# A change to a kernel

A Trainium2 kernel in Tile for eight cores. Each change is traced through the code before it is run; then its result is given, and at the end why.

## The reference

~~~python
import numpy as np
import jax
import jax.numpy as jnp
def _softmax(x, axis=-1):
    return jax.nn.softmax(x, axis=axis)
def _gelu(x):
    return jax.nn.gelu(x, approximate=True)
def _silu(x):
    return jax.nn.silu(x)
def _sigmoid(x):
    return jax.nn.sigmoid(x)
def _layernorm(x, axis=-1, eps=1e-5):
    m = jnp.mean(x, axis=axis, keepdims=True)
    v = jnp.var(x, axis=axis, keepdims=True)
    return (x - m) / jnp.sqrt(v + eps)
def _scatter_add(tgt, idx, src, axis=0):
    return tgt.at[idx].add(src)
def _segment_sum(src, seg, n):
    return jax.ops.segment_sum(src, seg, n)
kernel_name = 'mk_rec_standalone_d1_rec_c916c6'
def setup_float32(seed: int = 0):
    np.random.seed(seed)
    _w = jnp.asarray
    def _rec_inputs():
        import jax
        import jax.numpy as jnp
        _rk = jax.random.key(0)
        r_embedded_features = -0.000611745 + 1.00059 * jax.random.normal(jax.random.fold_in(_rk, 1), (1024, 39, 16), jnp.float32)
        return r_embedded_features
    r_embedded_features = _rec_inputs()
    def _L0_rec_setup():
        import jax, jax.numpy as jnp
        import numpy as np
        B, F0, D = (4096, 39, 16)
        CIN = [128, 128, 128]
        def _cin_layer(X0, Xi, W, b):
            H = W.shape[0]
            F0_, Fi = (X0.shape[1], Xi.shape[1])
            Wr = W.reshape(H, F0_, Fi)
            return jnp.einsum('hjk,bjd,bkd->bhd', Wr, X0, Xi) + b[None, :, None]
        key = jax.random.key(0)
        ks = jax.random.split(key, 4)
        x = jax.random.normal(ks[0], (B, F0, D), dtype=jnp.float32)
        fields = [F0] + CIN
        inp = {'embedded_features': x}
        for i in range(len(CIN)):
            cin = F0 * fields[i]
            cout = fields[i + 1]
            kw = jax.random.fold_in(ks[1], i)
            inp[f'W{i}'] = jax.random.normal(kw, (cout, cin), dtype=jnp.float32) / np.sqrt(cin)
            inp[f'b{i}'] = jnp.zeros((cout,), dtype=jnp.float32)
        return inp
    _L0_rec_all = _L0_rec_setup()
    _L0_rec_in = {k: v for k, v in _L0_rec_all.items() if k in ('W0', 'b0', 'W1', 'b1', 'W2', 'b2', )}
    del _L0_rec_all
    return {
        "r_embedded_features": r_embedded_features,
        "L0_rec_W0": _L0_rec_in["W0"],
        "L0_rec_b0": _L0_rec_in["b0"],
        "L0_rec_W1": _L0_rec_in["W1"],
        "L0_rec_b1": _L0_rec_in["b1"],
        "L0_rec_W2": _L0_rec_in["W2"],
        "L0_rec_b2": _L0_rec_in["b2"],
    }
def reference_float32(r_embedded_features, L0_rec_W0, L0_rec_b0, L0_rec_W1, L0_rec_b1, L0_rec_W2, L0_rec_b2):
    import jax
    import jax.numpy as jnp
    def _L0_rec_ref(embedded_features, W0, b0, W1, b1, W2, b2):
        import jax, jax.numpy as jnp
        import numpy as np
        B, F0, D = (4096, 39, 16)
        CIN = [128, 128, 128]
        def _cin_layer(X0, Xi, W, b):
            H = W.shape[0]
            F0_, Fi = (X0.shape[1], Xi.shape[1])
            Wr = W.reshape(H, F0_, Fi)
            return jnp.einsum('hjk,bjd,bkd->bhd', Wr, X0, Xi) + b[None, :, None]
        X0 = embedded_features
        Ws = [(W0, b0), (W1, b1), (W2, b2)]
        Xi = X0
        res = []
        for W, b in Ws:
            Xi = _cin_layer(X0, Xi, W, b)
            res.append(Xi.sum(axis=2))
        return jnp.concatenate(res, axis=1)
    y = _L0_rec_ref(r_embedded_features, L0_rec_W0, L0_rec_b0, L0_rec_W1, L0_rec_b1, L0_rec_W2, L0_rec_b2)
    return y
_drawn_inputs = setup_float32
def setup_float32(seed=0):
    import zlib
    import numpy as np
    out = dict(_drawn_inputs(seed))
    spreads = {'L0_rec_b0': (0.0, 0.1), 'L0_rec_b1': (0.0, 0.1), 'L0_rec_b2': (0.0, 0.1)}
    factors = {}
    for name, (base, spread) in spreads.items():
        noise = np.random.default_rng([zlib.crc32(name.encode()), seed]).standard_normal(out[name].shape)
        drawn = base * np.exp(spread * noise) if base else spread * noise
        out[name] = jnp.asarray(drawn.astype(out[name].dtype))
    for name, factor in factors.items():
        out[name] = (out[name] * factor).astype(out[name].dtype)
    return out
def setup_inputs():
    return {k: jnp.asarray(v).astype(jnp.bfloat16) for k, v in setup_float32(0).items()}
def reference(**inputs):
    out = reference_float32(**{k: v.astype(jnp.float32) for k, v in inputs.items()})
    return jax.tree.map(lambda v: v.astype(jnp.bfloat16), out)
~~~

## The kernel

This version passes the check below.

~~~python
from contextlib import ExitStack
import concourse.bass as bass
from concourse import mybir
from concourse.masks import make_identity
BF = mybir.dt.bfloat16
F32 = mybir.dt.float32
ACTF = mybir.ActivationFunctionType
MULT = mybir.AluOpType.mult
ADD = mybir.AluOpType.add
ET = mybir.EngineType
AXX = mybir.AxisListType.X
F = 39
D = 16
H = 128
P = 128
NB = [16, 32, 32, 32, 16]
NC = len(NB)
B0 = [sum(NB[:c]) for c in range(NC)]
BL = B0[-1]
XR = 59
def input_shard_spec():
    return {"r_embedded_features": (("core_a", "core_b", "hbm"), None, None),
            "L0_rec_W2": (("core_a", "core_b", "hbm"), None)}
def view(ap, dims, off=0, parts=None, p0=0):
    p = ap.ap[0]
    return bass.AP(ap.tensor, ap.offset + p0 * p[0] + off, [[p[0], parts or p[1]]] + [list(x) for x in dims])
def kernel(tc, ins, outs):
    nc = tc.nc
    x0 = ins["r_embedded_features"]
    w0, w1, w2 = (ins["L0_rec_W%d" % i] for i in range(3))
    b0, b1, b2 = (ins["L0_rec_b%d" % i] for i in range(3))
    out = outs[0]
    with (
        tc.tile_pool(name="const", bufs=1) as cst,
        tc.tile_pool(name="zp", bufs=4) as zp,
        tc.tile_pool(name="bp", bufs=2) as bp,
        tc.tile_pool(name="ps", bufs=2, space=bass.MemoryType.PSUM) as ps,
        tc.tile_pool(name="ps1", bufs=1, space=bass.MemoryType.PSUM) as ps1,
        tc.tile_pool(name="dr", bufs=1, space=bass.MemoryType.DRAM) as dr,
        ExitStack() as ms,
    ):
        ms.enter_context(tc.manual_schedule(engines={ET.PE, ET.DVE, ET.Activation, ET.SP, ET.Pool}))
        def ctile(shape, dt, name):
            return cst.tile(shape, dt, name=name)
        wb = ctile([P, 58, F], BF, "wb")
        w1n = bp.tile([P, F * H], BF, name="w1n", tag="wn", bufs=1)
        bb = ctile([P, 3], BF, "bb")
        w0v = w0[:, :].rearrange("h (j k) -> h j k", j=F)
        def load_w1(a, b):
            nc.sync.dma_start(out=w1n[:, a * H:b * H], in_=w1[:, a * H:b * H])
        xt0 = ctile([P, 256], BF, "xt0")
        xs = dr.tile([XR, 2048], BF, name="xs")
        x0v = x0[:, :, :].rearrange("b j d -> j b d")
        def load_x(dst, r0, r1, ba, bb_):
            nc.sync.dma_start(out=dst[r0:r1, ba * D:bb_ * D].rearrange("p (b d) -> p b d", d=D),
                              in_=x0v[r0 % F:r0 % F + r1 - r0, ba:bb_, :])
        nc.vector.memset(xt0[64:P, :], 0.0)
        load_x(xt0, 0, F, 0, NB[0])
        load_x(xt0, F, 64, 0, NB[0])
        nc.sync.dma_start(out=wb[:, 0:F, :], in_=w0v)
        nc.sync.dma_start(out=wb[:, F:58, :], in_=w0v[:, 0:58 - F, :])
        load_w1(36, 39)
        load_w1(0, 4)
        e1_ = B0[2]
        load_x(xs, 0, F, 0, e1_)
        load_x(xs, F, XR, NB[0], e1_)
        ident = ctile([P, P], BF, "ident")
        make_identity(nc, ident[:])
        load_w1(4, 12)
        for i, b in enumerate((b0, b1, b2)):
            nc.sync.dma_start(out=bb[:, i:i + 1], in_=b[:].unsqueeze(1))
        b1x = ctile([P, H], BF, "b1x")
        b2w = ctile([P, H], BF, "b2w")
        def load_bx(t, bias):
            v = bias[:]
            nc.sync.dma_start(out=t[:], in_=bass.AP(v.tensor, v.offset, [[0, P], [1, H]]))
        load_bx(b1x, b1)
        load_w1(12, 20)
        wz = ctile([P, 512], BF, "wz")
        nc.vector.memset(wz[:], 0.0)
        def warm(k, n=512):
            wp = ps1.tile([P, 512], F32, name="wp", tag="acc1")
            for _ in range(k):
                nc.tensor.matmul(wp[:, 0:n], lhsT=wz[:, 0:P], rhs=wz[:, 0:n], start=True, stop=True)
        warm(5)
        idd = ctile([P, 59], BF, "idd")
        nc.vector.tensor_copy(out=idd[:, 0:F], in_=ident[:, 0:F])
        nc.vector.tensor_copy(out=idd[:, F:59], in_=ident[:, 0:59 - F])
        sel = ctile([P, 8, 3, F], BF, "sel")
        nc.vector.tensor_copy(out=sel[:, 7, :, :], in_=view(ident[:], [[0, 3], [1, F]]))
        nc.vector.tensor_copy(out=sel[:, 0:7, :, :], in_=view(idd[:], [[3, 7], [1, 3], [1, F]]))
        rsel = ctile([P, 4, 4, 32], BF, "rsel")
        mask = ctile([P, 8], F32, "mask")
        mask2 = ctile([P, 2], F32, "mask2")
        xq = ctile([P, 16, 48], BF, "xq")
        e1 = ctile([P, P], BF, "e1")
        e16 = ctile([P, P], BF, "e16")
        bf = ctile([P, 3], F32, "bf")
        b2x = ctile([P, 1], F32, "b2x")
        for r in range(4):
            nc.scalar.copy(out=rsel[:, r, :, :], in_=view(ident[:], [[0, 4], [4, 32]], r))
        for t, val in ((e1, 1.0), (e16, float(D))):
            nc.gpsimd.memset(t[:], 0.0)
            nc.gpsimd.memset(t[0:1, :], val)
        def small_consts():
            nc.vector.tensor_reduce(out=mask[:], in_=ident[:].rearrange("p (b d) -> p b d", d=D), axis=AXX, op=ADD)
            nc.vector.tensor_reduce(out=mask2[:], in_=mask[:].rearrange("p (q e) -> p e q", e=2), axis=AXX, op=ADD)
            with nc.allow_low_precision("sum of one 1 and three 0"):
                nc.vector.tensor_reduce(out=qsum[:], in_=ident[:].rearrange("p (g b) -> p b g", b=32), axis=AXX, op=ADD)
            nc.vector.tensor_scalar_mul(out=b2x[:], in0=bf[:, 2:3], scalar1=16.0)
        wa = ctile([P, F, 58], BF, "wa")
        nc.gpsimd.tensor_copy(out=wa[:, :, F:58], in_=wb[:, 0:F, 0:58 - F])
        nc.gpsimd.tensor_copy(out=wa[:, 33:F, 0:F], in_=wb[:, 33:F, :])
        ws = ctile([P, 7, 3, F], BF, "ws")
        w0t = ctile([117, 7, H], BF, "w0t")
        def w0_add(eng, a, b):
            ns = 3 if b < 7 else 2
            eng.tensor_tensor(out=ws[:, a:b, 0:ns, :], in0=view(wa[:], [[3, b - a], [1, ns], [59, F]], 3 * a),
                                    in1=view(wb[:], [[3 * F, b - a], [F, ns], [F + 1, F]], 3 * F * a), op=ADD)
        def w0_tr():
            for a, b in ((0, 4), (4, 7)):
                tpw = ps1.tile([117, b - a, H], BF, name="tpw", tag="res") if a == 0 else \
                    ps.tile([117, b - a, H], BF, name="tpw", tag="t")
                for t in range(a, b):
                    m = 117 if t < 6 else 78
                    nc.tensor.transpose(tpw[0:m, t - a, :], view(ws[:], [[1, m]], t * 117), ident[:])
                if a == 0:
                    nc.scalar.copy(out=w0t[:, 0:4, :], in_=tpw[:])
                else:
                    nc.scalar.copy(out=w0t[:, 4:6, :], in_=tpw[:, 0:2, :])
                    nc.scalar.copy(out=w0t[0:78, 6, :], in_=tpw[0:78, 2, :])
        ar = ctile([117, 2048], BF, "ar")
        xsv = xs[:, :]
        XW = xsv.ap[0][0]
        def xsrc(dims, off):
            return bass.AP(xsv.tensor, xsv.offset + off, [list(x) for x in dims])
        def load_bt(c, bt=None, sa=0, sb=3):
            n, o = NB[c] * D, B0[c] * D
            if bt is None:
                bt = bp.tile([117, 7, n], BF, name="bt", tag="bt")
                nc.sync.dma_start(out=ar[:, o:o + n], in_=xsrc([[0, 3], [XW, F], [1, n]], o))
            for s in range(sa, sb):
                nt = 7 if s < 2 else 6
                nc.sync.dma_start(out=bt[s * F:(s + 1) * F, 0:nt, :], in_=xsrc([[XW, F], [3 * XW, nt], [1, n]], o + s * XW))
            return bt
        def load_xr_nat(c, xr=None):
            n, o = NB[c] * D, B0[c] * D
            xr = xr or bp.tile([P, 12, n], BF, name="xr", tag="xr")
            nc.sync.dma_start(out=xr[:, 9:12, :], in_=xsrc([[0, 128], [XW, 3], [1, n]], o + 36 * XW))
            return xr
        def load_xg(c, xr, g, eng=None):
            n, o = NB[c] * D, B0[c] * D
            (eng or nc.sync).dma_start(out=xr[:, g, :], in_=xsrc([[XW, 4], [0, 32], [1, n]], o + 4 * g * XW))
        def load_xr(c, xr, ga, gb, eng=None, js=range(4)):
            n, o = NB[c] * D, B0[c] * D
            for j in js:
                (eng or nc.sync).dma_start(out=xr[32 * j:32 * j + 32, ga:gb, :],
                                           in_=xsrc([[0, 32], [4 * XW, gb - ga], [1, n]], o + (4 * ga + j) * XW))
        w1t = ctile([P, F, H], BF, "w1t")
        w2t = ctile([P, F, H], BF, "w2t")
        w2m = ctile([P, 624], BF, "w2m")
        def w2_load():
            nc.sync.dma_start_transpose(out=w2m[:].rearrange("p (j k) -> p j k", k=16), in_=w2[:, :])
        def w2_share():
            return gather(w2m[:], 624, "w2g")
        def w2_place(w2g, b):
            a, e = 8 * b, min(8 * b + 8, F)
            nc.scalar.copy(out=view(w2t[:], [[H, e - a], [16, 8], [1, 16]], a * H),
                           in_=view(w2g[:], [[16, e - a], [624, 8], [1, 16]], a * 16))
        def prep_w(dst, i0, srcs, eng=0, defer=None):
            for q in range(0, len(srcs), 8):
                n = min(8, len(srcs) - q)
                tpw = ps.tile([P, 8, H], BF, name="tpw2", tag="t")
                for i in range(n):
                    nc.tensor.transpose(tpw[:, i, :], srcs[q + i], ident[:])
                if defer is not None:
                    defer.append(lambda tpw=tpw, q=q, n=n: (nc.vector.tensor_copy if eng else nc.scalar.copy)(
                        out=dst[:, i0 + q:i0 + q + n, :], in_=tpw[:, 0:n, :]))
                elif eng:
                    nc.vector.tensor_copy(out=dst[:, i0 + q:i0 + q + n, :], in_=tpw[:, 0:n, :])
                else:
                    nc.scalar.copy(out=dst[:, i0 + q:i0 + q + n, :], in_=tpw[:, 0:n, :])
        def w1g(g):
            return [view(w1n[:], [[4, 128]], 4 * g * H + r) for r in range(4)]
        x1 = ctile([P, 2048], BF, "x1")
        def l1_mm(acc, z, m, a, b, last=6):
            for t in range(a, b):
                nc.tensor.matmul(acc[:], lhsT=w0t[0:m, t, :], rhs=z[0:m, t - a, :], start=(t == 0), stop=(t == last))
        def rep_x1(c):
            n, o = NB[c] * D, B0[c] * D
            xk = bp.tile([P, 4, n], BF, name="xk", tag="xk")
            for r in range(4):
                rp = ps.tile([P, n], F32, name="rp", tag="g" if r < 2 else "t")
                nc.tensor.matmul(rp[:], lhsT=view(rsel[:], [[1, 128]], r * 128), rhs=x1[:, o:o + n], start=True, stop=True)
                nc.scalar.copy(out=xk[:, r, :], in_=rp[:])
            return xk
        def x1_evac(c, acc):
            n, o = NB[c] * D, B0[c] * D
            nc.scalar.activation(out=x1[:, o:o + n], in_=acc[:], func=ACTF.Identity, bias=bf[:, 0:1])
        nps = []
        def l1_first():
            n = NB[0] * D
            ap_ = ps.tile([117, n], F32, name="selp", tag="g")
            nc.tensor.matmul(ap_[:], lhsT=view(sel[:], [[1, 117]], 7 * 117), rhs=xt0[:], start=True, stop=True)
            nc.scalar.copy(out=ar[:, 0:n], in_=ap_[:])
            nc.scalar.copy(out=wa[:, 0:33, 0:F], in_=wb[:, 0:33, :])
            for g in range(3):
                load_xg(0, xr[0], g)
            load_w1(20, 28)
            zs = []
            bqs = []
            for q in range(4):
                a, b = 2 * q, min(2 * q + 2, 7)
                m = 117 if b < 7 else 78
                bq = ps.tile([117, 2, n], F32, name="selp", tag=("acc2", "g")[q % 2])
                for t in range(a, b):
                    nc.tensor.matmul(bq[0:m, t - a, :], lhsT=view(sel[:], [[1, m]], t * 117), rhs=xt0[:],
                                     start=True, stop=True)
                bqs.append((bq, m, a, b))
            for q in (0, 1, 3, 2):
                bq, m, a, b = bqs[q]
                if q == 2:
                    nc.vector.memset(view(wb[:], [[F + 1, F]]), 0.0)
                    w0_add(nc.vector, 0, 4)
                    w0_add(nc.vector, 4, 6)
                    w0_add(nc.vector, 6, 7)
                    load_xr(0, xr[0], 3, 9, nc.gpsimd)
                z = ctile([117, 2, n], BF, "z0%d" % q)
                nc.vector.tensor_tensor(out=z[0:m, 0:b - a, :], in0=bq[0:m, 0:b - a, :],
                                        in1=view(ar[:], [[0, b - a], [1, n]], 0, parts=m), op=MULT)
                zs.append((z, m, a, b))
            warm(3)
            prep_w(w1t, 36, [view(w1n[:], [[1, 128]], j * H) for j in (36, 37, 38)])
            late = []
            prep_w(w1t, 0, w1g(0), 1, late)
            w0_tr()
            nc.vector.tensor_copy(out=bf[:], in_=bb[:])
            late.pop()()
            np0 = ps.tile([P, 2, n], F32, name="np0", tag="acc2")
            for i in range(2):
                nc.tensor.matmul(np0[:, i, :], lhsT=view(ident[:], [[0, 128]], 36 + i),
                                 rhs=xt0[:], start=True, stop=True)
            acc = ps1.tile([P, n], F32, name="acc1", tag="acc1")
            for z, m, a, b in zs:
                l1_mm(acc, z, m, a, b, 5)
            x1_evac(0, acc)
            np1 = ps.tile([P, n], F32, name="np1", tag="t")
            nc.tensor.matmul(np1[:], lhsT=view(ident[:], [[0, 128]], 38), rhs=xt0[:], start=True, stop=True)
            tp12 = ps.tile([P, 8, H], BF, name="tpw2", tag="t")
            for i, w in enumerate(w1g(1) + w1g(2)):
                nc.tensor.transpose(tp12[:, i, :], w, ident[:])
            zn = zp.tile([P, 3, n], BF, name="zs", tag="zs", bufs=4)
            nc.vector.tensor_tensor(out=zn[:, 0:2, :], in0=np0[:], in1=view(x1[:], [[0, 2], [1, n]], 0), op=MULT)
            nc.vector.tensor_tensor(out=zn[:, 2, :], in0=np1[:], in1=x1[:, 0:n], op=MULT)
            xk = bp.tile([P, 4, n], BF, name="xk", tag="xk")
            for h in range(2):
                rp = ps.tile([P, 2, n], F32, name="rp", tag="g")
                for r in range(2):
                    nc.tensor.matmul(rp[:, r, :], lhsT=view(rsel[:], [[1, 128]], (2 * h + r) * 128), rhs=x1[:, 0:n],
                                     start=True, stop=True)
                nc.scalar.copy(out=xk[:, 2 * h:2 * h + 2, :], in_=rp[:])
            nc.vector.tensor_copy(out=w1t[:, 4:8, :], in_=tp12[:, 0:4, :])
            nc.scalar.copy(out=w1t[:, 8:12, :], in_=tp12[:, 4:8, :])
            nps.append(zn)
            return xk
        def l1_z(c, bt, a, b, eng, tag):
            n, o = NB[c] * D, B0[c] * D
            m = 117 if b < 7 else 78
            z = zp.tile([P, b - a, n], BF, name="zl", **tag)
            eng.tensor_tensor(out=z[0:m, :, :], in0=bt[0:m, a:b, :],
                              in1=view(ar[:], [[0, b - a], [1, n]], o, parts=m), op=MULT)
            return z
        def layer1(c, bt, mid=None, z7=None):
            n, o = NB[c] * D, B0[c] * D
            acc = ps1.tile([P, n], F32, name="acc1", tag="acc1")
            for a, b in ((0, 2), (2, 4), (4, 6), (6, 7)) if c == 1 else ((0, 3), (3, 6), (6, 7)):
                m = 117 if b < 7 else 78
                z = z7 if b == 7 and z7 else l1_z(c, bt, a, b, nc.vector, dict(tag="z"))
                l1_mm(acc, z, m, a, b)
            x1_evac(c, acc)
            if c == 1:
                return None
            xd = dr.tile([P, n], BF, name="xd%d" % c)
            nc.sync.dma_start(out=xd[:, :], in_=x1[:, o:o + n])
            if mid:
                mid()
            xk = bp.tile([P, 4, n], BF, name="xk", tag="xk")
            xdv = xd[:, :]
            def rd(r0, r1):
                nc.sync.dma_start(out=xk[:, r0:r1, :], in_=bass.AP(
                    xdv.tensor, xdv.offset + r0 * n, [[0, 4], [4 * n, 32], [1, (r1 - r0) * n]]))
            if c == 2:
                rd(0, 1)
                load_xr(2, xr[2], 5, 9)
                rd(1, 4)
            elif c == 3:
                rd(0, 1)
                rd(1, 4)
            else:
                rd(0, 4)
            return xk
        x2t = ctile([P, 16, P], BF, "x2t")
        G = ctile([P, 40, P], BF, "G")
        G4 = ctile([P, 40, 32], BF, "G4")
        qsum = ctile([P, 32], BF, "qsum")
        def l2_acc(c):
            n, ng = NB[c] * D, NB[c] // 8
            if c == NC - 1:
                accs = [ps.tile([P, H], F32, name="acc2", tag="acc2")[:], ps1.tile([P, H], F32, name="acc2b", tag="acc1")[:]]
                nc.tensor.matmul(accs[1], lhsT=e1[:], rhs=b1x[:], start=True, stop=False)
                return accs
            acc = ps.tile([P, n], F32, name="acc2", tag="acc2")
            return [acc[:, i * H:(i + 1) * H] for i in range(ng)] + [acc[:]]
        def l2_mm(c, acc, k, z, stop, groups=None):
            ng = NB[c] // 8
            for i in groups or range(ng):
                nc.tensor.matmul(acc[i], lhsT=z[:, i * H:(i + 1) * H], rhs=w1t[:, k, :],
                                 start=(i == 0 and k == (0 if c == 1 else 36)),
                                 stop=stop and (i == ng - 1 or c == NC - 1))
        def nat_z(c, xr, eng):
            n, o = NB[c] * D, B0[c] * D
            if eng is nc.vector:
                z = zp.tile([P, 3, n], BF, name="zs", tag="zs", bufs=4)
                eng.tensor_tensor(out=z[:], in0=xr[:, 9:12, :], in1=view(x1[:], [[0, 3], [1, n]], o), op=MULT)
            else:
                z = zp.tile([P, 3, n], BF, name="nz", tag="nz", bufs=1)
                for i in range(3):
                    eng.tensor_tensor(out=z[:, i, :], in0=xr[:, 9 + i, :], in1=x1[:, o:o + n], op=MULT)
            return z
        def l2_nat(c, acc, z):
            for i in range(3):
                l2_mm(c, acc, 36 + i, z[:, i, :], False)
        def l2_uz(c, xr, xk, r, ga, gb):
            n = NB[c] * D
            z = zp.tile([P, gb - ga, n], BF, name="z", tag="z")
            nc.vector.tensor_tensor(out=z[:], in0=xr[:, ga:gb, :], in1=view(xk[:], [[0, gb - ga], [1, n]], r * n), op=MULT)
            return z
        def l2_pz(c, xr, xk, r, g):
            n = NB[c] * D
            z = zp.tile([P, n], BF, name="pz", tag="pz", bufs=2)
            nc.gpsimd.tensor_tensor(out=z[:], in0=xr[:, g, :], in1=xk[:, r, :], op=MULT)
            return z
        def l2_unit(c, acc, xr, xk, r, ga, gb, last=False, z=None, pz=None):
            if z is None:
                z = l2_uz(c, xr, xk, r, ga, gb - 1 if pz else gb)
            if pz:
                for g in range(ga, gb):
                    l2_mm(c, acc, 4 * g + r, pz if g == gb - 1 else z[:, g - ga, :], last and g == gb - 1)
                return
            if last and c == NC - 1:
                for i in range(NB[c] // 8):
                    for g in range(ga, gb):
                        l2_mm(c, acc, 4 * g + r, z[:, g - ga, :], g == gb - 1, [i])
            else:
                for g in range(ga, gb):
                    l2_mm(c, acc, 4 * g + r, z[:, g - ga, :], last and g == gb - 1)
        def l2_gz(c, xr, xk, g, pool=False):
            n = NB[c] * D
            if pool:
                z = zp.tile([P, 4, n], BF, name="pg", tag="pg", bufs=1)
                for r in range(4):
                    nc.gpsimd.tensor_tensor(out=z[:, r, :], in0=xk[:, r, :], in1=xr[:, g, :], op=MULT)
                return z
            z = zp.tile([P, 4, n], BF, name="zs", tag="zs", bufs=4)
            nc.vector.tensor_tensor(out=z[:], in0=xk[:], in1=view(xr[:], [[0, 4], [1, n]], g * n), op=MULT)
            return z
        def l2_g(c, acc, xr, xk, g, last=False, z=None):
            if z is None:
                z = l2_gz(c, xr, xk, g)
            for r in range(4):
                l2_mm(c, acc, 4 * g + r, z[:, r, :], last and r == 3)
        def l2_end(c, acc):
            t0 = B0[c] // 8
            nt = NB[c] // 8
            if c == NC - 1:
                nc.vector.tensor_tensor(out=x2t[:, t0, :], in0=acc[0], in1=b1x[:], op=ADD)
                nc.scalar.copy(out=x2t[:, t0 + 1, :], in_=acc[1])
            elif c in (0, NC - 2):
                nc.vector.tensor_tensor(out=x2t[:, t0:t0 + nt, :], in0=acc[-1], in1=view(b1x[:], [[0, nt], [1, H]]), op=ADD)
            else:
                raw = zp.tile([P, nt, H], F32, name="raw", tag="raw", bufs=1)
                nc.scalar.copy(out=raw[:], in_=acc[-1].rearrange("p (t k) -> p t k", k=H))
                nc.gpsimd.tensor_tensor(out=x2t[:, t0:t0 + nt, :], in0=raw[:], in1=view(b1x[:], [[0, nt], [1, H]]), op=ADD)
        bd = ctile([P, 16, 2, 40], BF, "bd")
        def prep_bd(a, b_):
            for b in range(a, b_):
                nc.scalar.activation(out=bd[:, :, b, :], in_=xq[:, :, 0:40], func=ACTF.Copy, scale=mask2[:, b:b + 1])
        def gram_g(c):
            nt, t0 = NB[c] // 8, B0[c] // 8
            gps = [ps.tile([P, nt, 2, 40], F32, name="gp", tag=("g", "t")[i % 2]) for i in range(4)]
            for t in range(nt):
                for i in range(4):
                    nc.tensor.matmul(gps[i][:, t, :, :], lhsT=x2t[32 * i:32 * i + 32, t0 + t, :],
                                     rhs=bd[32 * i:32 * i + 32, t0 + t, :, :], start=True, stop=True)
            for i in range(4):
                dst = view(G[:], [[8, nt], [1, 2], [P, 40]], B0[c] + 2 * i)
                if c == NC - 1:
                    dst = view(G4[:], [[8, nt], [1, 2], [32, 40]], 2 * i)
                if c == NC - 1 and i % 2 == 1 or c == NC - 2 and i == 3:
                    pend.append((dst, gps[i]))
                else:
                    nc.scalar.copy(out=dst, in_=gps[i][:])
        def gram_last(c):
            t0 = B0[c] // 8
            for t in range(NB[c] // 8):
                if t == 0:
                    gps = [ps.tile([P, 2, 40], F32, name="gp", tag=("g", "t")[i % 2]) for i in range(4)]
                else:
                    gps = [(ps if i < 2 else ps1).tile([P, 2, 40], F32, name="gp", tag=("acc2", "acc2", "res", "acc1")[i])
                           for i in range(4)]
                for i in range(4):
                    nc.tensor.matmul(gps[i][:], lhsT=x2t[32 * i:32 * i + 32, t0 + t, :],
                                     rhs=bd[32 * i:32 * i + 32, t0 + t, :, :], start=True, stop=True)
                for i in range(4):
                    (nc.scalar.copy if i % 2 == 0 else nc.vector.tensor_copy)(
                        out=view(G4[:], [[1, 2], [32, 40]], 8 * t + 2 * i), in_=gps[i][:])
        pend = []
        def flush():
            for dst, gp in pend:
                nc.vector.tensor_copy(out=dst, in_=gp[:])
            pend.clear()
        r0s = ctile([P, P], BF, "r0s")
        r0t = ctile([P, 48, D - 2], F32, "r0t")
        def r0_sum(a, b):
            v = x1[:, a * D:b * D].rearrange("p (b d) -> p b d", d=D)
            w = D // 2
            while w:
                t = r0s[:, a:b].unsqueeze(2) if w == 1 else r0t[:, 0:b - a, D - 2 * w:D - w]
                nc.gpsimd.tensor_tensor(out=t, in0=v[:, :, 0:w], in1=v[:, :, w:2 * w], op=ADD)
                v, w = t, w // 2
        def gather(src, w, name):
            every = ctile([src.shape[0], 8, w], BF, name)
            with tc.collective(replica_groups=[list(range(8))], shared_outs=[every[:]], sems=1) as cc:
                (recv,) = cc.sems
                inc = cc.remote_dma_broadcast_einops(every[:], src, remote_sem=recv, repeat="R p f -> S p R f")
                cc.wait_inc(recv, inc, acquire=[every[:]])
            return every
        outv = out[:, :].rearrange("(r b) h -> b r h", r=8)
        xr = {0: bp.tile([P, 12, NB[0] * D], BF, name="xr", tag="xr")}
        xk = {0: l1_first()}
        bt = load_bt(1)
        load_w1(28, 36)
        xr[1] = bp.tile([P, 12, NB[1] * D], BF, name="xr", tag="xr")
        load_x(xs, 0, F, e1_, B0[3])
        load_x(xs, F, XR, e1_, B0[3])
        load_xr(1, xr[1], 0, 6)
        load_xr_nat(1, xr[1])
        load_xr(1, xr[1], 6, 9)
        acc = l2_acc(0)
        for i in range(3):
            l2_mm(0, acc, 36 + i, nps[0][:, i, :], False)
        prep_w(w1t, 12, w1g(3) + w1g(4))
        n0 = NB[0] * D
        for h in range(2):
            z = zp.tile([P, 2, n0], BF, name="zh", tag="zh", bufs=2)
            nc.vector.tensor_tensor(out=z[:], in0=xk[0][:, 2 * h:2 * h + 2, :], in1=view(xr[0][:], [[0, 2], [1, n0]]), op=MULT)
            for r in range(2):
                l2_mm(0, acc, 2 * h + r, z[:, r, :], False)
        prep_w(w1t, 20, w1g(5) + w1g(6))
        l2_g(0, acc, xr[0], xk[0], 1)
        l2_g(0, acc, xr[0], xk[0], 2)
        l2_g(0, acc, xr[0], xk[0], 3)
        l2_g(0, acc, xr[0], xk[0], 5)
        l2_g(0, acc, xr[0], xk[0], 4, z=l2_gz(0, xr[0], xk[0], 4, True))
        z6_ = l2_gz(0, xr[0], xk[0], 6)
        for r in range(2):
            l2_mm(0, acc, 24 + r, z6_[:, r, :], False)
        layer1(1, bt)
        prep_w(w1t, 28, w1g(7))
        late8 = []
        prep_w(w1t, 32, w1g(8), 1, late8)
        bts = {2: load_bt(2)}
        load_x(xs, F, 48, 0, NB[0])
        load_x(xs, 0, F, B0[3], P)
        load_x(xs, F, XR, B0[3], P)
        for r in range(2, 4):
            l2_mm(0, acc, 24 + r, z6_[:, r, :], False)
        z7_, z8_ = l2_gz(0, xr[0], xk[0], 7), l2_gz(0, xr[0], xk[0], 8)
        late8.pop()()
        xk[1] = rep_x1(1)
        l2_g(0, acc, xr[0], xk[0], 7, z=z7_)
        l2_g(0, acc, xr[0], xk[0], 8, True, z=z8_)
        small_consts()
        prev = acc
        nc.scalar.dma_start_transpose(out=xq[:], in_=xs[0:48, :])
        nc.gpsimd.memset(G4[:, :, NB[-1]:32], 0.0)
        for c in range(1, NC):
            acc = l2_acc(c)
            def unit(u):
                if c == 3 and u == 0:
                    l2_unit(c, acc, xr[c], xk[c], u, 0, 4)
                    l2_unit(c, acc, xr[c], xk[c], u, 4, 9, pz=pzs[u])
                elif c == 3:
                    l2_unit(c, acc, xr[c], xk[c], u, 0, 9, u == 3, pz=pzs[u])
                elif c <= 2:
                    l2_unit(c, acc, xr[c], xk[c], u, 0, 5)
                    l2_unit(c, acc, xr[c], xk[c], u, 5, 9, u == 3, pz=pzs.get(u))
                else:
                    l2_unit(c, acc, xr[c], xk[c], u, 0, 9, u == 3)
            if c == NC - 1:
                rb = ctile([BL, 2, H], BF, "rb")
            elif c == 1:
                pz5 = [l2_pz(c, xr[c], xk[c], u, 5) for u in range(2)]
                nz1 = nat_z(c, xr[c], nc.gpsimd)
            if c + 1 < NC:
                z7 = l1_z(c + 1, bts[c + 1], 6, 7, nc.gpsimd, dict(tag="z7", bufs=1))
                if c == 2:
                    r0_sum(0, B0[2])
                if c == 3:
                    w2g = w2_share()
                    pzs = [l2_pz(c, xr[c], xk[c], u, 8) for u in range(2)]
            if c > 1:
                if c < NC - 1:
                    l2_end(c - 1, prev)
                l2_nat(c, acc, nz)
            if c + 1 < NC:
                xr[c + 1] = load_xr_nat(c + 1)
                if c == 1:
                    load_xr(c + 1, xr[c + 1], 0, 3)
                    bts[3] = load_bt(3, None, 0, 2)
                else:
                    load_xr(c + 1, xr[c + 1], 0, 9)
            if c == 1:
                pzs = {u: l2_pz(c, xr[c], xk[c], u, 8) for u in (2, 3)}
            def mid():
                if c == 1:
                    load_bt(3, bts[3], 2, 3)
                    load_xr(2, xr[2], 3, 5)
                elif c + 2 < NC:
                    bts[c + 2] = load_bt(c + 2)
            if c == 1:
                for ga in (0, 3, 6):
                    l2_unit(c, acc, xr[c], xk[c], 0, ga, ga + 3, pz=pz5[0] if ga == 3 else None)
                l2_unit(c, acc, xr[c], xk[c], 1, 0, 3)
                l2_unit(c, acc, xr[c], xk[c], 1, 3, 6, pz=pz5[1])
                l2_unit(c, acc, xr[c], xk[c], 1, 6, 9)
            if c + 1 < NC:
                xk[c + 1] = layer1(c + 1, bts[c + 1], mid, z7)
                if c == 1:
                    w2_load()
                    load_bx(b2w, b2)
            if c + 1 < NC:
                if c > 1:
                    r0_sum(B0[c], B0[c + 1])
                nz = nat_z(c + 1, xr[c + 1], nc.gpsimd)
                if c == 2:
                    pzs = {3: l2_pz(c, xr[c], xk[c], 3, 8)}
            if c > 1:
                unit(0)
            if c == 1:
                l2_nat(c, acc, nz1)
            if c == NC - 1:
                r0p = ps1.tile([P, H], BF, name="r0p", tag="res")
                nc.tensor.transpose(r0p[:], r0s[:], ident[:])
                r0 = ctile([P, H], BF, "r0")
                nc.scalar.copy(out=r0[:], in_=r0p[:])
                ea = gather(r0[:], H, "ea")
                nc.sync.dma_start(out=outv[:, :, 0:H], in_=ea[:])
                zu1 = l2_uz(c, xr[c], xk[c], 1, 0, 9)
                l2_end(c - 1, prev)
                gram_g(c - 1)
                l2_unit(c, acc, xr[c], xk[c], 1, 0, 9, z=zu1)
            elif c > 1:
                gram_g(c - 1)
                unit(1)
                if c == 3:
                    pzs += [l2_pz(c, xr[c], xk[c], u, 8) for u in range(2, 4)]
                    r0_sum(BL, P)
            flush()
            if c == 2:
                pass
            if c == 3:
                pass
            if c == NC - 1:
                r2p = ps1.tile([P, BL], F32, name="r2p", tag="res")
                for j in range(F):
                    nc.tensor.matmul(r2p[:], lhsT=w2t[:, j, :], rhs=G[:, j, 0:BL], start=(j == 0), stop=(j == F - 1))
                r2s = ctile([P, BL], BF, "r2s")
                nc.scalar.activation(out=r2s[:], in_=r2p[:], func=ACTF.Identity, bias=b2x[:])
            if c == NC - 1:
                z = l2_uz(c, xr[c], xk[c], 2, 0, 9)
                for g in range(6):
                    l2_mm(c, acc, 4 * g + 2, z[:, g, :], False)
                r2q = ps.tile([BL, 2, H], BF, name="r2q", tag="g")
                nc.tensor.transpose(r2q[:, 0, :], G[:, 39, 0:BL], ident[:])
                nc.tensor.transpose(r2q[:, 1, :], r2s[:], ident[:])
                nc.scalar.copy(out=rb[:], in_=r2q[:])
                eb = gather(rb[:].rearrange("p l h -> p (l h)"), 2 * H, "eb")
                nc.sync.dma_start(out=outv[0:BL, :, H:3 * H], in_=eb[:])
                for g in range(6, 9):
                    l2_mm(c, acc, 4 * g + 2, z[:, g, :], False)
            else:
                unit(2)
            if c == NC - 2:
                for b in range(5):
                    w2_place(w2g, b)
            if c < NC - 1:
                unit(3)
                if c == 1:
                    l2_end(0, prev)
                    nc.vector.memset(xq[:, :, 39:40], 1.0)
                    prep_bd(0, 2)
                    gram_g(0)
            else:
                l2_unit(c, acc, xr[c], xk[c], 3, 0, 9, True)
                l2_end(c, acc)
            prev = acc
        c = NC - 1
        gram_last(c)
        nb = NB[c]
        rp = ps.tile([P, H], F32, name="rl", tag="t")
        for j in range(F):
            g = 32 * (j % 4)
            nc.tensor.matmul(rp[g:g + 32, :], lhsT=G4[:, j, :], rhs=w2t[:, j, :], start=(j < 4), stop=(j + 4 >= F))
        rc = ctile([P, H], BF, "rc")
        nc.scalar.copy(out=rc[:], in_=rp[:])
        fp = ps.tile([nb, 2, H], F32, name="fp", tag="g")
        nc.tensor.matmul(fp[:, 0, :], lhsT=G4[:, 39, 0:nb], rhs=ident[:], start=True, stop=True)
        nc.tensor.matmul(fp[:, 1, :], lhsT=e16[:, 0:nb], rhs=b2w[:], start=True, stop=False)
        nc.tensor.matmul(fp[:, 1, :], lhsT=qsum[:, 0:nb], rhs=rc[:], start=False, stop=True)
        rl = ctile([nb, 2, H], BF, "rl2")
        nc.scalar.copy(out=rl[:], in_=fp[:])
        ec = gather(rl[:].rearrange("p l h -> p (l h)"), 2 * H, "ec")
        nc.sync.dma_start(out=outv[BL:P, :, H:3 * H], in_=ec[:])
~~~

## The check

Each version is built for the chip and then run in the instruction-level simulator with its race detector on. The run must end, and the outputs must be finite and agree with the reference within bounds. A version can fail by a data race, a semaphore race, a deadlock, NaN or inf, wrong values, a read of memory that it has not written, or a refusal by the build. The simulator fills memory that was never written with NaN and refuses most reads of bytes that still belong to an earlier tile. Tile gives a tile its slot at its first write; tiles of one tag take their slots in the order in which the code first writes them, while other ready work may be reordered; a deadlock over slots is found when the kernel is built.

## Change 1, to the kernel above

~~~diff
--- before.py
+++ after.py
@@ -273,10 +273,10 @@
         def layer1(c, bt, mid=None, z7=None):
             n, o = NB[c] * D, B0[c] * D
             acc = ps1.tile([P, n], F32, name="acc1", tag="acc1")
-            for a, b in ((0, 2), (2, 4), (4, 6), (6, 7)) if c == 1 else ((0, 3), (3, 6), (6, 7)):
+            for a, b in ((0, 2), (2, 4), (6, 7), (4, 6)) if c == 1 else ((0, 3), (3, 6), (6, 7)):
                 m = 117 if b < 7 else 78
                 z = z7 if b == 7 and z7 else l1_z(c, bt, a, b, nc.vector, dict(tag="z"))
-                l1_mm(acc, z, m, a, b)
+                l1_mm(acc, z, m, a, b, 5 if c == 1 else 6)
             x1_evac(c, acc)
             if c == 1:
                 return None
@@ -463,9 +463,9 @@
         l2_g(0, acc, xr[0], xk[0], 5)
         l2_g(0, acc, xr[0], xk[0], 4, z=l2_gz(0, xr[0], xk[0], 4, True))
         z6_ = l2_gz(0, xr[0], xk[0], 6)
-        for r in range(2):
+        for r in range(1):
             l2_mm(0, acc, 24 + r, z6_[:, r, :], False)
-        layer1(1, bt)
+        layer1(1, bt, None, l1_z(1, bt, 6, 7, nc.gpsimd, dict(tag="z7", bufs=1)))
         prep_w(w1t, 28, w1g(7))
         late8 = []
         prep_w(w1t, 32, w1g(8), 1, late8)
@@ -473,7 +473,7 @@
         load_x(xs, F, 48, 0, NB[0])
         load_x(xs, 0, F, B0[3], P)
         load_x(xs, F, XR, B0[3], P)
-        for r in range(2, 4):
+        for r in range(1, 4):
             l2_mm(0, acc, 24 + r, z6_[:, r, :], False)
         z7_, z8_ = l2_gz(0, xr[0], xk[0], 7), l2_gz(0, xr[0], xk[0], 8)
         late8.pop()()
@@ -483,7 +483,6 @@
         small_consts()
         prev = acc
         nc.scalar.dma_start_transpose(out=xq[:], in_=xs[0:48, :])
-        nc.gpsimd.memset(G4[:, :, NB[-1]:32], 0.0)
         for c in range(1, NC):
             acc = l2_acc(c)
             def unit(u):
@@ -506,6 +505,7 @@
                 z7 = l1_z(c + 1, bts[c + 1], 6, 7, nc.gpsimd, dict(tag="z7", bufs=1))
                 if c == 2:
                     r0_sum(0, B0[2])
+                    nc.gpsimd.memset(G4[:, :, NB[-1]:32], 0.0)
                 if c == 3:
                     w2g = w2_share()
                     pzs = [l2_pz(c, xr[c], xk[c], u, 8) for u in range(2)]
@@ -529,9 +529,10 @@
                 elif c + 2 < NC:
                     bts[c + 2] = load_bt(c + 2)
             if c == 1:
-                for ga in (0, 3, 6):
-                    l2_unit(c, acc, xr[c], xk[c], 0, ga, ga + 3, pz=pz5[0] if ga == 3 else None)
+                l2_unit(c, acc, xr[c], xk[c], 0, 0, 3)
+                l2_unit(c, acc, xr[c], xk[c], 0, 3, 6, pz=pz5[0])
                 l2_unit(c, acc, xr[c], xk[c], 1, 0, 3)
+                l2_unit(c, acc, xr[c], xk[c], 0, 6, 9)
                 l2_unit(c, acc, xr[c], xk[c], 1, 3, 6, pz=pz5[1])
                 l2_unit(c, acc, xr[c], xk[c], 1, 6, 9)
             if c + 1 < NC:
@@ -614,11 +615,12 @@
             nc.tensor.matmul(rp[g:g + 32, :], lhsT=G4[:, j, :], rhs=w2t[:, j, :], start=(j < 4), stop=(j + 4 >= F))
         rc = ctile([P, H], BF, "rc")
         nc.scalar.copy(out=rc[:], in_=rp[:])
-        fp = ps.tile([nb, 2, H], F32, name="fp", tag="g")
-        nc.tensor.matmul(fp[:, 0, :], lhsT=G4[:, 39, 0:nb], rhs=ident[:], start=True, stop=True)
-        nc.tensor.matmul(fp[:, 1, :], lhsT=e16[:, 0:nb], rhs=b2w[:], start=True, stop=False)
-        nc.tensor.matmul(fp[:, 1, :], lhsT=qsum[:, 0:nb], rhs=rc[:], start=False, stop=True)
+        fps = [ps.tile([nb, H], F32, name="fp", tag="g") for _ in range(2)]
         rl = ctile([nb, 2, H], BF, "rl2")
-        nc.scalar.copy(out=rl[:], in_=fp[:])
+        nc.tensor.matmul(fps[0][:], lhsT=G4[:, 39, 0:nb], rhs=ident[:], start=True, stop=True)
+        nc.tensor.matmul(fps[1][:], lhsT=e16[:, 0:nb], rhs=b2w[:], start=True, stop=False)
+        nc.vector.tensor_copy(out=rl[:, 0, :], in_=fps[0][:])
+        nc.tensor.matmul(fps[1][:], lhsT=qsum[:, 0:nb], rhs=rc[:], start=False, stop=True)
+        nc.scalar.copy(out=rl[:, 1, :], in_=fps[1][:])
         ec = gather(rl[:].rearrange("p l h -> p (l h)"), 2 * H, "ec")
         nc.sync.dma_start(out=outv[BL:P, :, H:3 * H], in_=ec[:])
~~~

### Trace

1. Hunks in order.
 - `layer1`: for c == 1 the tile groups become (0,2), (2,4), (6,7), (4,6), and `last` becomes 5. Touches PSUM tag `acc1`, tag `z`, `w0t`.
 - Before the loop: only r = 0 of `z6_` goes ahead of `layer1(1)`, which now receives a Pool-made product under tag `z7`, one buffer.
 - r = 1..3 of `z6_` follow afterwards. Touches the c = 0 accumulator in tag `acc2`.
 - The `G4` memset moves from before the loop to trip c == 2, on Pool.
 - For c == 1, unit 0's groups 6..8 move behind unit 1's groups 0..2. Touches tags `z`, `pz`.
 - Tail: the single `fp` becomes two `[nb, H]` tiles of tag `g`. DVE evacuates one, ACT the other, both into `rl`.

2. Accumulation in `layer1(1)`. The flags are `start=(t == 0), stop=(t == last)`. The new order is t = 0, 1, 2, 3, 6, 4, 5. Start falls on the first matmul and stop on t = 5, the last issued. For c = 2..4 the groups are (0,3), (3,6), (6,7) with last = 6, as before. For t = 6, `m = 117 if b < 7 else 78` gives 78, and `z[0:m, t - a, :]` is index 0 of a one-plane tile. For (4,6), m = 117 and the indices are 0 and 1. All seven products are added exactly once.

3. Does the Pool product read bytes already written? `l1_z(1, bt, 6, 7, nc.gpsimd, ...)` reads `bt[0:78, 6:7, :]` and `ar[0:78, 256:768]`. `load_bt(1)` writes planes 0..6 for s = 0 and 1, since `nt = 7 if s < 2 else 6`, so partitions 0..77 of plane 6 are filled. Their `xs` rows are 18..56 and 19..57, covered by `load_x(xs, 0, F, 0, e1_)` and `load_x(xs, F, XR, NB[0], e1_)` over columns 256..767. The `ar` columns come from the DMA inside `load_bt(1)`. Both operands lie in SBUF and the output is bf16 in SBUF. The Trainium skill, on its PSUM page, bars GpSimd from PSUM; no PSUM is involved here. Rows 78..127 of the product stay unwritten, and the matmul stops at row 78.

4. Slot of tag `z7`, one buffer. First writes in order: block 1 (new), then blocks 2, 3 and 4 from trips c = 1, 2, 3. All have at most one plane of 512 bf16 columns, so the slot does not grow. Block 2's write on Pool waits for the PE matmul t = 6 of `layer1(1)`. That matmul needs the first Pool product, `w0t`, and DVE products issued earlier. None of these stands behind block 2's write. Pool's preceding work is `l2_gz(0, ..., 4, True)`, which needs only `xk[0]` and `xr[0]`, and its `pg` slot is used once. There is no cycle.
 The slot of `bt` has one further reader, that Pool instruction. `load_bt(3, None, 0, 2)` reuses block 1's slot under two buffers and waits for it; Pool reaches it without needing anything from that load.

5. Does splitting `z6_` disturb c = 0? k = 24 is issued before `layer1(1)`, k = 25, 26, 27 after. `w1t[:, 20:28]` comes from `prep_w(w1t, 20, w1g(5) + w1g(6))`, ahead of both places. The start for c = 0 belongs to k = 36, long past, and `layer1` accumulates in `acc1`, a different tile from `acc2`. Stop stays on group 8. Tag `zs` has four slots: zn, g1, g2, g3, then g5 over zn, g6 over g1, g7 over g2, g8 over g3. The products overwritten by g7 and g8 are consumed on PE before k = 24, so holding `z6_` slightly longer blocks neither.

6. The `G4` memset. Columns 16..31 are cleared. Who touches `G4` first? `gram_g` addresses it only for c == NC − 1, and it is called with c − 1 at most 3, or with 0; so it never does. `gram_last` writes `8 * t + 2 * i` plus 0 or 1, so columns 0..15 only. The sole reader of 16..31 is `lhsT=G4[:, j, :]` in the tail. The memset sits under `if c + 1 < NC`, reached at c == 2, and its tracked write precedes that read in the code. Nothing after it overwrites those columns.

7. Unit order for c = 1. PE now takes k = 0, 4, 8; 12, 16, 20; then 1, 5, 9; then 24, 28, 32; then 13, 17, 21; 25, 29, 33. `start=(i == 0 and k == 0)` is still the first matmul in the bank. The other three column groups find the bits cleared and overwrite, which the Trainium skill's PSUM page describes for disjoint columns. Every k of units 0 and 1 appears once. The stop remains in unit 3.
 Could the slots lock? DVE writes the `z` products in the order PE consumes them: each `l2_unit` call issues its product and then its matmuls. Four slots therefore always free from the front. `layer1(1)` now takes three of them rather than four; this only shifts positions in the ring.
 For `pz`, two slots: `pz5[0]` is read at 3..5 of unit 0, `pz5[1]` at 3..5 of unit 1. The later `pzs` writes for u = 2 and 3 wait on those. Neither is needed by PE before then, and block 2's `z7` is ahead of them on Pool. `nz1` is likewise written before them, and the later `nz` waits only for `l2_nat(c, acc, nz1)`, whose inputs are already issued.

8. The tail in PSUM. `gram_last` at t == 0 gives tag `g` to `gps[0]` and `gps[2]`; both are evacuated by ACT. At t == 1 it uses `acc2`, `acc2`, `res`, `acc1`. So `fps[0]` and `fps[1]` are first written over the two released `g` slots, in that order, with two buffers and two tiles. PE waits only for ACT copies issued before. No further tile of tag `g` follows.
 Flags: `fps[0]` is a single start/stop matmul. `fps[1]` is opened by the bias matmul and closed by the `qsum` one, with no other start in its bank. DVE reads `fps[0]` while PE may write `fps[1]`: is this a bank collision? `ps` pads each tile to a bank, so the banks differ. ACT reads `fps[1]` after its closing matmul.

9. Operands of the tail. `rl[:, 0, :]` comes from DVE and `rl[:, 1, :]` from ACT; the halves are disjoint, and both are fp32 PSUM reads into bf16 SBUF. `gather` reads the whole of `rl` after both writes in code, so its read depends on both. `rc`, `qsum`, `e16` and `b2w` keep their writers. The internals of the collective are not printed beyond the calls, and those calls are unchanged.

10. Weighing. No duplicated or missing k, no misplaced start, no slot cycle and no unwritten read was found. The riskiest new access is the Pool read of `bt[0:78, 6]` with its one-buffer `z7` slot; it is closed by `nt = 7 if s < 2 else 6` and by PE consuming t = 6 in `layer1(1)` before block 2's product is wanted. The forecast is that this version passes.

Verdict before the run: it passes the check (chance of passing: 91 in 100).

### Result

The version passed the check.

## Why change 1 passed

A near version gave wrong values:

~~~text
AssertionError: relative error 2.717320e-01 > 2e-2
assert 0.27173199002541004 < 0.02
~~~

From that version to this one:

~~~diff
--- before.py
+++ after.py
@@ -618,5 +618,5 @@
         fps = [ps.tile([nb, H], F32, name="fp", tag="g") for _ in range(2)]
         rl = ctile([nb, 2, H], BF, "rl2")
-        nc.tensor.matmul(fps[0][:], lhsT=G4[:, 0, 0:nb], rhs=ident[:], start=True, stop=True)
+        nc.tensor.matmul(fps[0][:], lhsT=G4[:, 39, 0:nb], rhs=ident[:], start=True, stop=True)
         nc.tensor.matmul(fps[1][:], lhsT=e16[:, 0:nb], rhs=b2w[:], start=True, stop=False)
         nc.vector.tensor_copy(out=rl[:, 0, :], in_=fps[0][:])
~~~

The easiest place to break is the rewritten tail. The old matmul into `fp[:, 0, :]` is retyped for `fps[0]`, and its result alone becomes `rl[:, 0, :]`, the layer-two sums that the last `outv` store puts in columns H to 2H for local rows 112 to 127.

The line that keeps it right is `lhsT=G4[:, 39, 0:nb]`. `nc.vector.memset(xq[:, :, 39:40], 1.0)` makes column 39 all ones. `prep_bd` copies columns 0:40 under the two-batch mask, and `gram_last` writes all 40 into `G4`. So `G4[:, 39, b]` is the plain sum of layer two over d, which the reference calls `Xi.sum(axis=2)`. Multiplying by `ident` turns it to batch rows.

The near version read `G4[:, 0, 0:nb]`, the same sum weighted by field 0. That is written and finite, correctly shaped and ordered, so only the comparison objects: `relative error 2.717320e-01 > 2e-2`. The message names no element, but this index is the sole difference between the two versions.

The deciding rule, that column 39 carries the ones, comes from the code. The reordered accumulations also hold: `layer1(1)` starts at t = 0 and stops at t = 5, its last matmul.

On a chip. No chip run of this version is shown, and a pass in the simulator leaves that open.

The trace in hindsight. The forecast was right. Step 2 decides layer one: all seven t once, start first, stop on t = 5. Step 7's list of 18 k values for units 0 and 1 recounts correctly, as does its three `z` slots for `layer1(1)`. Step 8 closes slots, flags and banks of the tail, and step 6 the moved memset.

One gap: step 8 calls `fps[0]` "a single start/stop matmul" and step 9 checks `rc`, `qsum`, `e16` and `b2w`, yet neither asks what column 39 of `G4` holds, the index on which the near version failed.

Step 9 leaves the collective's internals unread, and says so. The pass settles its doubts over the slots, since a slot deadlock is found when the kernel is built; that the two `fps` banks differ rests on the padding of each PSUM tile to a bank, as step 8 argues.

To carry over. When a tail matmul is retyped into new tiles, compare each operand index with the removed line and trace what that column holds: a wrong but written column of the same shape gives finite, wrong values that no ordering check sees.
